# A change to a kernel

A Trainium2 kernel in Tile for eight cores. Each change is traced through the code before it is run; then its result is given, and at the end why.

## The inputs

From the reference program:

~~~python
kernel_name = 'mk_sandwich_d1_jaxref_r8_552990'
~~~

The reference program's inputs, by name, type and shape, before any split over the cores:

~~~text
L0_attn_values: bfloat16 [8, 256, 128]
L0_attn_input_weights: bfloat16 [128, 128]
L0_attn_output_weight: bfloat16 [128, 128]
L0_ffn_centroids: bfloat16 [8, 128]
L0_ffn_ln_g: bfloat16 [8, 128]
L0_ffn_ln_b: bfloat16 [8, 128]
L0_ffn_W1: bfloat16 [8, 128, 512]
L0_ffn_b1: bfloat16 [8, 512]
L0_ffn_W2: bfloat16 [8, 512, 128]
L0_ffn_b2: bfloat16 [8, 128]
~~~

## The kernel

This version passes the check below.

~~~python
import math
import numpy as np
from concourse import bass, mybir
from concourse.libnrt import (
    PhysicalAddress,
    get_dma_mask_from_physical,
    logical_to_physical_core_id,
)
F32 = mybir.dt.float32
F16 = mybir.dt.float16
I32 = mybir.dt.int32
BF16 = mybir.dt.bfloat16
I16 = mybir.dt.int16
AF = mybir.ActivationFunctionType
OP = mybir.AluOpType
AX = mybir.AxisListType
ET = mybir.EngineType
EPS = 1e-5
CORES = ("core_a", "core_b", "hbm")
def input_shard_spec():
    return {"L0_attn_values": (CORES, None, None)}
GAIN = 16.0
def _attn_table():
    stds = np.array([1.0, 2.0, 4.0, 8.0])
    p = np.arange(128)[:, None]
    tab = np.zeros((128, 4, 257), np.float64)
    for j, s in enumerate(stds):
        even = 2 * (p - np.arange(128)[None, :]) + s
        odd = 2 * (p - np.arange(129)[None, :]) + 1 + s
        dist = np.concatenate([even, odd], axis=1)
        tab[:, j, :] = GAIN * np.exp(-0.5 * (dist / s) ** 2) / (s * math.sqrt(2.0 * math.pi))
    return tab.astype(np.float16).reshape(128, 4 * 257)
def kernel(tc, ins, outs):
    nc = tc.nc
    out = outs[0]
    v, s, g, pe = nc.vector, nc.scalar, nc.gpsimd, nc.tensor
    tab_d = nc.inline_tensor(_attn_table(), "gauss")
    engines = {ET.PE, ET.Activation, ET.DVE, ET.Pool, ET.SP}
    with (
        tc.sbuf_pool(name="c", bufs=1) as C,
        tc.psum_pool(name="ps", bufs=1) as PS,
        tc.manual_schedule(engines=engines),
    ):
        def sb(name, shape, dt=F32):
            return C.tile(shape, dt, name=name)
        def ps(name, bank, shape, dt=F32):
            return PS.tile(shape, dt, name=name, tag=f"b{bank}")
        x = sb("x", [128, 2, 128], BF16)
        nc.sync.dma_start(
            out=x[:].rearrange("p t d -> p (t d)"),
            in_=ins["L0_attn_values"][0].rearrange("(p t) d -> p (t d)", t=2),
        )
        win = sb("win", [128, 128], BF16)
        s.dma_start(out=win[:], in_=ins["L0_attn_input_weights"][:, :])
        tab = sb("tab", [128, 4, 257], F16)
        nc.sync.dma_start(out=tab[:].rearrange("p j c -> p (j c)"), in_=tab_d[:, :])
        wout = sb("wout", [128, 128], BF16)
        nc.sync.dma_start(out=wout[:], in_=ins["L0_attn_output_weight"][:, :])
        ones = sb("ones", [128, 128], BF16)
        v.memset(ones[:], 1.0)
        eps_t = {}
        for i, val in enumerate((EPS, EPS * EPS)):
            eps_t[val] = sb(f"eps{i}", [128, 1])
            v.memset(eps_t[val][:], val)
        prm = sb("prm", [128, 4, 128], BF16)
        v.memset(prm[:], 0.0)
        b1 = sb("b1", [128, 512], BF16)
        v.memset(b1[:], 0.0)
        nc.sync.dma_start(out=prm[0:8, 1, :], in_=ins["L0_ffn_ln_g"][:, :])
        w1 = sb("w1", [128, 8, 512], BF16)
        w2 = sb("w2", [128, 8, 4, 128], BF16)
        w1d = ins["L0_ffn_W1"].rearrange("e d f -> d e f")
        w2d = ins["L0_ffn_W2"].rearrange("e (m c) d -> m e (c d)", c=4)
        for h in range(4):
            es = slice(2 * h, 2 * h + 2)
            nc.sync.dma_start(out=w1[:, es, :], in_=w1d[:, es, :])
        for h in range(4):
            es = slice(2 * h, 2 * h + 2)
            nc.sync.dma_start(out=w2[:, es].rearrange("m e c d -> m e (c d)"), in_=w2d[:, es, :])
        warm = sb("warm", [128, 1])
        s.activation(warm[:], ones[:, 0:1], AF.Abs_reciprocal_sqrt)
        ident = sb("ident", [128, 128], BF16)
        g.affine_select(ident[:], ones[:], [[-1, 128]], OP.is_equal, 0.0, base=0, channel_multiplier=1)
        ident16 = sb("ident16", [128, 128], F16)
        g.affine_select(ident16[:], ones[:], [[-1, 128]], OP.is_equal, 0.0, base=0, channel_multiplier=1)
        g.dma_start(out=prm[0:8, 0, :], in_=ins["L0_ffn_centroids"][:, :])
        g.dma_start(out=b1[0:8, :], in_=ins["L0_ffn_b1"][:, :])
        g.dma_start(out=prm[0:8, 2, :], in_=ins["L0_ffn_ln_b"][:, :])
        g.dma_start(out=prm[0:8, 3, :], in_=ins["L0_ffn_b2"][:, :])
        woutp = sb("woutp", [128, 128], BF16)
        g.tensor_copy(
            woutp[:].rearrange("o (j a e) -> o j a e", j=4, a=2),
            wout[:].rearrange("o (a j e) -> o j a e", a=2, j=4),
        )
        cmat = sb("cmat", [128, 128], BF16)
        g.tensor_scalar(cmat[:], ident[:], 1.0, -1.0 / 128, OP.mult, OP.add)
        tri = sb("tri", [128, 128], BF16)
        g.affine_select(tri[:], ones[:], [[1, 128]], OP.is_gt, 0.0, base=0, channel_multiplier=-1)
        base3 = sb("base3", [128, 2, 8], BF16)
        g.iota(base3[:], [[0, 2], [2, 8]], base=0, channel_multiplier=0, allow_small_or_imprecise_dtypes=True)
        first8 = sb("first8", [128, 2, 8])
        g.iota(first8[:], [[0, 2], [-1, 8]], base=8, channel_multiplier=0, allow_small_or_imprecise_dtypes=True)
        code = sb("code", [128, 512], I16)
        g.iota(code[:].rearrange("p (a b) -> p a b", a=8), [[256, 8], [1, 64]], base=0, channel_multiplier=0)
        sel = sb("sel", [128, 8, 64], BF16)
        g.tensor_copy(sel[:], ident[:, 0:8].unsqueeze(2).to_broadcast([128, 8, 64]))
        zj = ps("zj", 7, [128, 4, 128])
        def stats(src, name):
            st = sb(name, [128, 2, 3])
            v.bn_stats(st[:].rearrange("p a b -> p (a b)"), src)
            return st
        def rsqrt(st, name, mul=1.0, eps=EPS):
            r = sb(name, [128, 2])
            s.activation(r[:], st[:, :, 2], AF.Abs_reciprocal_sqrt, bias=eps_t[eps][:], scale=mul / 128)
            return r
        st1 = stats(x[:].rearrange("p t d -> p d t"), "st1")
        xm = sb("xm", [128, 2, 128], F16)
        for t in range(2):
            v.tensor_scalar(xm[:, t], x[:, t], st1[:, t, 1:2], 1.0 / GAIN, OP.subtract, OP.mult)
        r1 = rsqrt(st1, "r1")
        tpw = ps("tpw", 2, [128, 2, 128], BF16)
        pe.transpose(tpw[:, 0, :], win[:], ident[:])
        winT = sb("winT", [128, 128], BF16)
        s.activation(
            winT[:].rearrange("i (j a e) -> i j a e", j=4, a=2),
            tpw[:, 0, :].rearrange("i (a j e) -> i j a e", a=2, j=4),
            AF.Copy,
        )
        xnT = [sb(f"xnT{t}", [128, 128], F16) for t in range(2)]
        tpn = [ps(f"tpn{t}", t, [128, 128], F16) for t in range(2)]
        pe.transpose(tpn[0][:], xm[:, 0, :], ident16[:])
        pe.transpose(tpn[1][:], xm[:, 1, :], ident16[:])
        s.copy(xnT[0][:], tpn[0][:])
        v.tensor_copy(xnT[1][:], tpn[1][:])
        v_ps = [ps(f"v_ps{t}", 3 + t, [128, 128]) for t in range(2)]
        pe.matmul(v_ps[0][:], lhsT=xnT[0][:], rhs=winT[:], start=True, stop=True)
        cc_ps = ps("cc_ps", 1, [128, 5, 8])
        pe.matmul(cc_ps[:, 0, :], lhsT=prm[:, 0, :], rhs=ident[:, 0:8], start=True, stop=True)
        pe.matmul(v_ps[1][:], lhsT=xnT[1][:], rhs=winT[:], start=True, stop=True)
        cTr = sb("cTr", [128, 8], BF16)
        v.tensor_copy(cTr[:], cc_ps[:, 0, :])
        vh = [sb(f"vh{t}", [128, 128], F16) for t in range(2)]
        s.activation(vh[0][:], v_ps[0][:], AF.Copy, scale=r1[:, 0:1])
        v.tensor_scalar(vh[1][:], v_ps[1][:], r1[:, 1:2], None, OP.mult)
        pe.transpose(tpw[:, 1, :], woutp[:], ident[:])
        woutT = sb("woutT", [128, 128], BF16)
        s.copy(woutT[:], tpw[:, 1, :])
        pe.matmul(cc_ps[:, 1, :], lhsT=cmat[:], rhs=cTr[:], start=True, stop=True)
        cT = sb("cT", [128, 2, 8], BF16)
        v.tensor_copy(cT[:, 0, :], cc_ps[:, 1, :])
        v.tensor_tensor(cT[:, 1, :], cc_ps[:, 1, :], cT[:, 0, :], OP.subtract)
        at_ps = [ps(f"at_ps{t}", 5 + t, [128, 128]) for t in range(2)]
        def mix(kb):
            for j in range(4):
                for t in range(2):
                    off = 0 if t == kb else (129 if kb == 0 else 128)
                    pe.matmul(
                        at_ps[t][32 * j : 32 * j + 32, :],
                        lhsT=vh[kb][:, 32 * j : 32 * j + 32],
                        rhs=tab[:, j, off : off + 128],
                        start=kb == 0, stop=kb == 1, tile_position=(0, 32 * j), skip_group_check=True,
                    )
        mix(0)
        mix(1)
        ah = [sb(f"ah{t}", [128, 128], F16) for t in range(2)]
        v.tensor_copy(ah[0][:], at_ps[0][:])
        s.copy(ah[1][:], at_ps[1][:])
        w1v = w1[:].rearrange("d e (m c) -> d e c m", c=4)
        b1v = b1[:].rearrange("e (m c) -> e c m", c=4)
        h_ps, hps = {}, {}
        def onehot(e, n):
            return ident[:, e : e + 1].to_broadcast([128, n])
        def bias_b(pair):
            if pair < 3:
                hp = ps(f"h_ps{pair}", (3, 4, 2)[pair], [128, 4, 2, 64])
                h_ps[pair] = [hp[:, f] for f in range(4)]
                hps[pair] = hp
            else:
                hp = hps[3] = ps("h_ps3", 1, [128, 2, 2, 64])
                h_ps[pair] = [hp[:, 0], hp[:, 1]] + [zj[:, 2 + f].rearrange("p (i c) -> p i c", i=2) for f in range(2)]
            for f in range(4):
                pe.matmul(
                    h_ps[pair][f], lhsT=b1v[:, f, :],
                    rhs=ident[:, 2 * pair : 2 * pair + 2].unsqueeze(2).to_broadcast([128, 2, 64]),
                    start=f == 0 or (pair == 3 and f == 2), stop=False, skip_group_check=True,
                )
        def bias_l(pair):
            for i in range(2):
                e = 2 * pair + i
                for f in range(4):
                    pe.matmul(
                        h_ps[pair][f][:, i], lhsT=w1v[:, e, f, :], rhs=bTh[:, e : e + 1].to_broadcast([128, 64]),
                        start=False, stop=False, skip_group_check=True,
                    )
        for i in range(2):
            pe.matmul(cc_ps[:, 2, :], lhsT=woutp[:], rhs=cT[:, i, :], start=i == 0, stop=i == 1)
        wc = sb("wc", [128, 8], F16)
        v.tensor_copy(wc[:], cc_ps[:, 2, :])
        bias_b(0)
        a_ps = ps("a_ps", 0, [128, 2, 128])
        for t in range(2):
            pe.matmul(a_ps[:, t], lhsT=ah[t][:], rhs=woutT[:], start=True, stop=True)
        l1_ps = ps("l1_ps", 5, [128, 2, 8])
        for t in range(2):
            for i in range(2):
                pe.matmul(l1_ps[:, t, :], lhsT=xnT[t][:], rhs=cT[:, i, :], start=i == 0, stop=i == 1)
        l2_ps = ps("l2_ps", 6, [128, 2, 8])
        for t in range(2):
            pe.matmul(l2_ps[:, t, :], lhsT=ah[t][:], rhs=wc[:], start=True, stop=True)
        for i in range(2):
            pe.matmul(cc_ps[:, 3 + i, :], lhsT=prm[:, 1 + i, :], rhs=ident[:, 0:8], start=True, stop=True)
        l1 = sb("l1", [128, 2, 8])
        s.activation(l1[:], l1_ps[:], AF.Copy, scale=GAIN)
        l2 = sb("l2", [128, 2, 8])
        s.copy(l2[:], l2_ps[:])
        st2 = stats(a_ps[:].rearrange("p t d -> p d t"), "st2")
        bTh = sb("bTh", [128, 8], BF16)
        s.copy(bTh[:], cc_ps[:, 4, :])
        ra = rsqrt(st2, "ra")
        gbT = sb("gbT", [128, 2, 8])
        s.copy(gbT[:], cc_ps[:, 3:5, :])
        gT, bT = gbT[:, 0, :], gbT[:, 1, :]
        bias_b(1)
        bias_l(0)
        bb_ps = ps("bb_ps", 6, [128, 4, 128])
        for b in range(4):
            pe.matmul(bb_ps[:, b], lhsT=sel[:, 2 * b : 2 * b + 2, :], rhs=prm[:, 3, :], start=b == 0, stop=True, skip_group_check=True)
        b2b = sb("b2b", [128, 4, 128])
        s.copy(b2b[:], bb_ps[:])
        bias_l(1)
        lg = sb("lg", [128, 2, 8])
        g.tensor_tensor(lg[:], l2[:], ra[:].unsqueeze(2).to_broadcast([128, 2, 8]), OP.mult)
        g.tensor_tensor(lg[:], lg[:], l1[:], OP.add)
        x2p = sb("x2p", [128, 2, 128])
        for t in range(2):
            v.scalar_tensor_tensor(x2p[:, t], a_ps[:, t], ra[:, t : t + 1], x[:, t], OP.mult, OP.add)
        mx = sb("mx", [128, 2])
        v.tensor_reduce(mx[:], lg[:], AX.X, OP.max)
        ge = sb("ge", [128, 2, 8], BF16)
        v.tensor_tensor(ge[:], lg[:], mx[:].unsqueeze(2).to_broadcast([128, 2, 8]), OP.is_ge)
        rk_ps = ps("rk_ps", 5, [128, 2, 8])
        cnt_ps = zj[:, 0, 0:8]
        pe.matmul(rk_ps[:], lhsT=ones[:], rhs=base3[:], start=True, stop=False, skip_group_check=True)
        pe.matmul(rk_ps[:, 0:2, :], lhsT=tri[:], rhs=ge[:], start=False, stop=False, skip_group_check=True)
        pe.matmul(rk_ps[:, 1, :], lhsT=ones[:, 0:128], rhs=ge[:, 0, :], start=False, stop=True, skip_group_check=True)
        for t in range(2):
            pe.matmul(cnt_ps, lhsT=ones[:, 0:128], rhs=ge[:, t, :], start=t == 0, stop=t == 1)
        st3 = stats(x2p[:].rearrange("p t d -> p d t"), "st3")
        rx = rsqrt(st3, "rx", 1.0 + EPS, EPS * EPS)
        nm3 = sb("nm3", [128, 2])
        g.tensor_scalar(nm3[:], st3[:, :, 1], -1.0, 0.0, OP.mult, OP.add)
        tk = sb("tk", [128, 2, 128], BF16)
        xc = sb("xc", [128, 128])
        sl = sb("sl", [128, 2, 8])
        slot = sb("slot", [128, 2])
        v.tensor_tensor(sl[:], rk_ps[:], ge[:], OP.mult)
        v.tensor_scalar(xc[:], x2p[:, 0], st3[:, 0, 1:2], None, OP.subtract)
        v.tensor_reduce(slot[:], sl[:], AX.X, OP.add)
        s.activation(tk[:, 0], xc[:], AF.Copy, scale=rx[:, 0:1])
        g.tensor_scalar(tk[:, 1], x2p[:, 1], nm3[:, 1:2], rx[:, 1:2], OP.add, OP.mult)
        P = sb("P", [128, 2, 512], BF16)
        for t in range(2):
            v.tensor_scalar(P[:, t], code[:], slot[:, t : t + 1], None, OP.is_equal)
        rt = rsqrt(st3, "rt")
        fl = sb("fl", [128, 2])
        flag = sb("flag", [128, 1], I32)
        v.tensor_reduce(fl[:, 0:1], cnt_ps, AX.X, OP.max)
        v.tensor_reduce(fl[:, 1:2], cnt_ps, AX.X, OP.add)
        v.tensor_scalar(fl[:, 0:1], fl[:, 0:1], 64.0, None, OP.is_gt)
        v.scalar_tensor_tensor(flag[:], fl[:, 1:2], 256.0, fl[:, 0:1], OP.not_equal, OP.add)
        bias_b(2)
        bias_l(2)
        bias_b(3)
        bias_l(3)
        xs_ps = [ps(f"xs_ps{i}", 5 * i, [128, 4, 64]) for i in range(2)]
        for t in range(2):
            for i in range(2):
                pe.matmul(xs_ps[i][:].rearrange("p a b -> p (a b)"), lhsT=tk[:, t], rhs=P[:, t, 256 * i : 256 * i + 256], start=t == 0, stop=t == 1)
        xs = sb("xs", [128, 8, 64], BF16)
        for i in range(4):
            es, ls = slice(2 * i, 2 * i + 2), slice(2 * (i % 2), 2 * (i % 2) + 2)
            v.tensor_tensor(xs[:, es], xs_ps[i // 2][:, ls], gT[:, es].unsqueeze(2).to_broadcast([128, 2, 64]), OP.mult)
        S = [sb(f"S{t}", [128, 4, 128], BF16) for t in range(2)]
        S_ps = ps("S_ps", 6, [128, 2, 4, 128], BF16)
        for t in range(2):
            for b in range(4):
                pe.transpose(S_ps[:, t, b], P[:, t, 128 * b : 128 * b + 128], ident[:])
        s.copy(S[0][:], S_ps[:, 0])
        tr = sb("tr", [128, 2, 128], BF16)
        for t in range(2):
            g.tensor_scalar(tr[:, t], x2p[:, t], nm3[:, t : t + 1], rt[:, t : t + 1], OP.add, OP.mult)
        x2 = sb("x2", [128, 2, 128])
        mr = sb("mr", [128, 2])
        g.tensor_tensor(mr[:], st2[:, :, 1], ra[:], OP.mult)
        g.tensor_scalar(mr[:], mr[:], -1.0, 0.0, OP.mult, OP.add)
        for t in range(2):
            g.tensor_scalar(x2[:, t], x2p[:, t], mr[:, t : t + 1], 1.0, OP.add, OP.mult)
        h = sb("h", [128, 4, 4, 2, 64], BF16)
        y_ps = [ps(f"y_ps{i}", (0, 5, 3, 4)[i], [128, 128]) for i in range(4)]
        y = sb("y", [128, 4, 128], BF16)
        for e in range(8):
            for f in range(4):
                pe.matmul(h_ps[e // 2][f][:, e % 2], lhsT=w1v[:, e, f, :], rhs=xs[:, e, :], start=False, stop=True, skip_group_check=True)
        def h_src(b, lo, hi):
            if b < 3:
                return hps[b][:, lo:hi]
            return hps[3][:] if lo == 0 else zj[:, 2:4].rearrange("p f (i c) -> p f i c", i=2)
        def relu_act(b, lo=0, hi=4):
            s.activation(h[:, b, lo:hi], h_src(b, lo, hi), AF.Relu)
        def relu_dve(b, lo=0, hi=4):
            v.tensor_scalar(h[:, b, lo:hi], h_src(b, lo, hi), 0.0, None, OP.max)
        relu_act(0, 0, 2)
        relu_act(0, 2, 4)
        relu_dve(1)
        relu_act(2)
        relu_dve(3, 0, 2)
        relu_act(3, 2, 4)
        s.copy(S[1][:], S_ps[:, 1])
        for b in range(4):
            for f in range(4):
                for i in range(2):
                    e = 2 * b + i
                    pe.matmul(
                        y_ps[b][64 * i : 64 * i + 64, :], lhsT=h[:, b, f, i, :], rhs=w2[:, e, f, :],
                        start=f == 0, stop=f == 3, tile_position=(0, 64 * i), skip_group_check=True,
                    )
        for t in range(2):
            pe.matmul(zj[:, t], lhsT=ident[:], rhs=tr[:, t], start=t == 0, stop=False, skip_group_check=True)
        for b in range(4):
            v.tensor_tensor(y[:, b], y_ps[b][:], b2b[:, b], OP.add)
        z_ps = zj[:, 0:2]
        for b in range(4):
            for t in range(2):
                pe.matmul(z_ps[:, t], lhsT=S[t][:, b, :], rhs=y[:, b], start=False, stop=t == 1 and b == 3, skip_group_check=True)
        over = nc.values_load(flag[0:1, 0:1], engines=[ET.PE, ET.Activation, ET.DVE], min_val=0, max_val=2)
        with tc.If(over != 0):
            cand = sb("cand", [128, 2, 8])
            v.tensor_tensor(cand[:], ge[:], first8[:], OP.mult)
            top = sb("top", [128, 2])
            v.tensor_reduce(top[:], cand[:], AX.X, OP.max)
            one = sb("one", [128, 2, 8])
            v.tensor_tensor(one[:], cand[:], top[:].unsqueeze(2).to_broadcast([128, 2, 8]), OP.is_ge)
            xn_ps = ps("xnf_ps", 0, [128, 2, 128], BF16)
            for t in range(2):
                pe.transpose(xn_ps[:, t, :], tk[:, t, :], ident[:])
            xnf = sb("xnf", [128, 256], BF16)
            s.copy(xnf[:], xn_ps[:].rearrange("p t d -> p (t d)"))
            zf = sb("zf", [128, 2, 128])
            v.tensor_copy(zf[:], tr[:])
            for e in range(8):
                xg = sb(f"xg{e % 2}", [128, 256], BF16)
                s.activation(xg[:], xnf[:], AF.Identity, bias=bT[:, e : e + 1], scale=gT[:, e : e + 1])
                hf = sb(f"hf{e % 2}", [128, 4, 256], BF16)
                for k in range(2):
                    hf_ps = ps(f"hf_ps{e}{k}", 1 + k, [128, 2, 256])
                    for i in range(2):
                        f = 2 * k + i
                        pe.matmul(hf_ps[:, i], lhsT=b1v[:, f, :], rhs=onehot(e, 256), start=i == 0, stop=False, skip_group_check=True)
                        pe.matmul(hf_ps[:, i], lhsT=w1v[:, e, f, :], rhs=xg[:], start=False, stop=True, skip_group_check=True)
                    s.activation(hf[:, 2 * k : 2 * k + 2], hf_ps[:], AF.Relu)
                yf_ps = ps(f"yf_ps{e}", 3, [128, 2, 128])
                for t in range(2):
                    pe.matmul(yf_ps[:, t], lhsT=onehot(e, 128), rhs=prm[:, 3, :], start=t == 0, stop=False, skip_group_check=True)
                    for f in range(4):
                        pe.matmul(yf_ps[:, t], lhsT=hf[:, f, 128 * t : 128 * t + 128], rhs=w2[:, e, f, :], start=False, stop=f == 3, skip_group_check=True)
                for t in range(2):
                    v.scalar_tensor_tensor(zf[:, t], yf_ps[:, t], one[:, t, e : e + 1], zf[:, t], OP.mult, OP.add)
            v.tensor_copy(z_ps[:], zf[:])
        st4 = stats(z_ps[:].rearrange("p t d -> p d t"), "st4")
        rz = rsqrt(st4, "rz")
        u = sb("u", [128, 2, 128])
        res = sb("res", [128, 2, 128], BF16)
        for t in range(2):
            v.tensor_scalar(u[:, t], z_ps[:, t], st4[:, t, 1:2], None, OP.subtract)
        for t in range(2):
            v.scalar_tensor_tensor(res[:, t], u[:, t], rz[:, t : t + 1], x2[:, t], OP.mult, OP.add)
        recv = C.tile([128, 8, 256], BF16, name="recv")
        outv = out.rearrange("r (p t) d -> p r (t d)", t=2)
        s.dma_start(out=outv[:, 0], in_=res[:].rearrange("p t d -> p (t d)"))
        with tc.collective(replica_groups=[list(range(8))], shared_outs=[recv[:]], sems=1) as coll:
            (got,) = coll.sems
            for arm in tc.SwitchCoreId([ET.Pool, ET.SP], n=512):
                rank = arm.logical % 8
                root = logical_to_physical_core_id(arm.logical - rank, arm.node_id_4 & 1, trn_type="TRN2")
                if rank == 0:
                    inc = 0
                    for r in range(1, 8):
                        src = logical_to_physical_core_id(arm.logical + r, arm.node_id_4 & 1, trn_type="TRN2")
                        inc += bin(get_dma_mask_from_physical(src, arm.pa.phys)).count("1")
                    coll.wait_entry_barrier(synchronizes=[recv[:]])
                    coll.wait_inc(got, inc, acquire=[recv[:]])
                    nc.sync.dma_start(out=outv[:, 1:8], in_=recv[:, 1:8])
                else:
                    dst = PhysicalAddress.from_phys(root)
                    coll.remote_dma(
                        recv[:, rank], res[:].rearrange("p t d -> p (t d)"),
                        remote_sem=got, pid=dst.pnc, routing_id=dst.rid,
                        dma_engine_mask=get_dma_mask_from_physical(arm.pa.phys, root),
                    )
~~~

## The check

Each version is built for the chip and then run in the instruction-level simulator with its race detector on. The run must end, and the outputs must be finite and agree with the reference within bounds. A version can fail by a data race, a semaphore race, a deadlock, NaN or inf, wrong values, a read of memory that it has not written, or a refusal by the build. The simulator fills memory that was never written with NaN and refuses most reads of bytes that still belong to an earlier tile. Tile gives a tile its slot at its first write; tiles of one tag take their slots in the order in which the code first writes them, while other ready work may be reordered; a deadlock over slots is found when the kernel is built.

## Change 1, to the kernel above

~~~diff
--- before.py
+++ after.py
@@ -100,6 +100,9 @@
         g.iota(base3[:], [[0, 2], [2, 8]], base=0, channel_multiplier=0, allow_small_or_imprecise_dtypes=True)
         first8 = sb("first8", [128, 2, 8])
         g.iota(first8[:], [[0, 2], [-1, 8]], base=8, channel_multiplier=0, allow_small_or_imprecise_dtypes=True)
+        codeT = sb("codeT", [128, 4])
+        g.iota(codeT[0:64, :], [[512, 4]], base=0, channel_multiplier=1, allow_small_or_imprecise_dtypes=True)
+        g.iota(codeT[64:128, :], [[512, 4]], base=256, channel_multiplier=1, allow_small_or_imprecise_dtypes=True)
         code = sb("code", [128, 512], I16)
         g.iota(code[:].rearrange("p (a b) -> p a b", a=8), [[256, 8], [1, 64]], base=0, channel_multiplier=0)
         sel = sb("sel", [128, 8, 64], BF16)
@@ -239,10 +242,12 @@
         ge = sb("ge", [128, 2, 8], BF16)
         v.tensor_tensor(ge[:], lg[:], mx[:].unsqueeze(2).to_broadcast([128, 2, 8]), OP.is_ge)
         rk_ps = ps("rk_ps", 5, [128, 2, 8])
-        cnt_ps = zj[:, 0, 0:8]
         pe.matmul(rk_ps[:], lhsT=ones[:], rhs=base3[:], start=True, stop=False, skip_group_check=True)
         pe.matmul(rk_ps[:, 0:2, :], lhsT=tri[:], rhs=ge[:], start=False, stop=False, skip_group_check=True)
         pe.matmul(rk_ps[:, 1, :], lhsT=ones[:, 0:128], rhs=ge[:, 0, :], start=False, stop=True, skip_group_check=True)
+        bias_b(2)
+        row_ps = ps("row_ps", 6, [128, 264])
+        cnt_ps = row_ps[:, 256:264]
         for t in range(2):
             pe.matmul(cnt_ps, lhsT=ones[:, 0:128], rhs=ge[:, t, :], start=t == 0, stop=t == 1)
         st3 = stats(x2p[:].rearrange("p t d -> p d t"), "st3")
@@ -256,36 +261,38 @@
         v.tensor_tensor(sl[:], rk_ps[:], ge[:], OP.mult)
         v.tensor_scalar(xc[:], x2p[:, 0], st3[:, 0, 1:2], None, OP.subtract)
         v.tensor_reduce(slot[:], sl[:], AX.X, OP.add)
+        s16 = sb("s16", [128, 2], F16)
+        g.tensor_copy(s16[:], slot[:])
         s.activation(tk[:, 0], xc[:], AF.Copy, scale=rx[:, 0:1])
         g.tensor_scalar(tk[:, 1], x2p[:, 1], nm3[:, 1:2], rx[:, 1:2], OP.add, OP.mult)
         P = sb("P", [128, 2, 512], BF16)
         for t in range(2):
             v.tensor_scalar(P[:, t], code[:], slot[:, t : t + 1], None, OP.is_equal)
+        bias_l(2)
+        for t in range(2):
+            pe.matmul(row_ps[:, 128 * t : 128 * t + 128], lhsT=s16[:, t : t + 1].to_broadcast([128, 128]), rhs=ident16[:], start=False, stop=True, skip_group_check=True)
+        row = sb("row", [128, 264], F16)
+        s.copy(row[:], row_ps[:])
         rt = rsqrt(st3, "rt")
         fl = sb("fl", [128, 2])
         flag = sb("flag", [128, 1], I32)
-        v.tensor_reduce(fl[:, 0:1], cnt_ps, AX.X, OP.max)
-        v.tensor_reduce(fl[:, 1:2], cnt_ps, AX.X, OP.add)
+        v.tensor_reduce(fl[:, 0:1], row[:, 256:264], AX.X, OP.max)
+        v.tensor_reduce(fl[:, 1:2], row[:, 256:264], AX.X, OP.add)
         v.tensor_scalar(fl[:, 0:1], fl[:, 0:1], 64.0, None, OP.is_gt)
         v.scalar_tensor_tensor(flag[:], fl[:, 1:2], 256.0, fl[:, 0:1], OP.not_equal, OP.add)
-        bias_b(2)
-        bias_l(2)
         bias_b(3)
-        bias_l(3)
         xs_ps = [ps(f"xs_ps{i}", 5 * i, [128, 4, 64]) for i in range(2)]
         for t in range(2):
             for i in range(2):
                 pe.matmul(xs_ps[i][:].rearrange("p a b -> p (a b)"), lhsT=tk[:, t], rhs=P[:, t, 256 * i : 256 * i + 256], start=t == 0, stop=t == 1)
+        bias_l(3)
         xs = sb("xs", [128, 8, 64], BF16)
         for i in range(4):
             es, ls = slice(2 * i, 2 * i + 2), slice(2 * (i % 2), 2 * (i % 2) + 2)
             v.tensor_tensor(xs[:, es], xs_ps[i // 2][:, ls], gT[:, es].unsqueeze(2).to_broadcast([128, 2, 64]), OP.mult)
-        S = [sb(f"S{t}", [128, 4, 128], BF16) for t in range(2)]
-        S_ps = ps("S_ps", 6, [128, 2, 4, 128], BF16)
-        for t in range(2):
-            for b in range(4):
-                pe.transpose(S_ps[:, t, b], P[:, t, 128 * b : 128 * b + 128], ident[:])
-        s.copy(S[0][:], S_ps[:, 0])
+        S = sb("S", [128, 4, 256], BF16)
+        for b in range(4):
+            g.tensor_scalar(S[:, b], row[:, 0:256], codeT[:, b : b + 1], None, OP.is_equal)
         tr = sb("tr", [128, 2, 128], BF16)
         for t in range(2):
             g.tensor_scalar(tr[:, t], x2p[:, t], nm3[:, t : t + 1], rt[:, t : t + 1], OP.add, OP.mult)
@@ -309,13 +316,11 @@
             s.activation(h[:, b, lo:hi], h_src(b, lo, hi), AF.Relu)
         def relu_dve(b, lo=0, hi=4):
             v.tensor_scalar(h[:, b, lo:hi], h_src(b, lo, hi), 0.0, None, OP.max)
-        relu_act(0, 0, 2)
-        relu_act(0, 2, 4)
+        relu_act(0)
         relu_dve(1)
         relu_act(2)
         relu_dve(3, 0, 2)
         relu_act(3, 2, 4)
-        s.copy(S[1][:], S_ps[:, 1])
         for b in range(4):
             for f in range(4):
                 for i in range(2):
@@ -331,7 +336,7 @@
         z_ps = zj[:, 0:2]
         for b in range(4):
             for t in range(2):
-                pe.matmul(z_ps[:, t], lhsT=S[t][:, b, :], rhs=y[:, b], start=False, stop=t == 1 and b == 3, skip_group_check=True)
+                pe.matmul(z_ps[:, t], lhsT=S[:, b, 128 * t : 128 * t + 128], rhs=y[:, b], start=False, stop=t == 1 and b == 3, skip_group_check=True)
         over = nc.values_load(flag[0:1, 0:1], engines=[ET.PE, ET.Activation, ET.DVE], min_val=0, max_val=2)
         with tc.If(over != 0):
             cand = sb("cand", [128, 2, 8])
~~~

### Trace

1. Hunks in order.
   - (a) New `codeT` [128,4] fp32, filled by two `g.iota` on partitions 0:64 and 64:128.
   - (b) `cnt_ps` leaves `zj` (bank 7) for `row_ps[:, 256:264]` in bank 6; `bias_b(2)` moves up to before the count matmuls.
   - (c) New `s16` (F16, Pool), two matmuls into `row_ps[:, 0:256]`, a ScalarE copy to `row` F16 [128,264].
   - (d) `fl` reduces read `row`, not PSUM.
   - (e) `bias_l(2)` comes before the row matmuls; `bias_l(3)` goes after the `xs_ps` matmuls.
   - (f) `S_ps`, eight transposes and both `s.copy(S[..])` are removed; `S` [128,4,256] BF16 is made by four `g.tensor_scalar`.
   - (g) `relu_act(0)` in one piece. (h) The `z_ps` matmuls take `S[:, b, 128*t:...]`.

2. `codeT` values. The former S came from transposing `P[:, t, 128*b + q]`, where `code` column 128b+q holds 256·a + c with a = 2b + q//64, c = q%64. That is 512b + 256·(q//64) + q%64. For q=0, b=0 it is 0; q=63, b=1 gives 575; q=64, b=0 gives 256; q=127, b=3 gives 1855. New: lower half 512b + p gives 0 and 575. Upper half is 256 + 512b + p with p counted from the start of the slice: p=0 gives 256, p=63, b=3 gives 1855. Does `channel_multiplier` count from the slice start? Counting from the start makes every value agree, while absolute counting would give 320 at q=64. The Trainium skill does not say which, and no other iota in the kernel starts off partition 0. The base of 256 fits slice-relative counting; this stays a small residue.

3. Who holds bank 6 before `row_ps`? The order of tag b6 is `at_ps1`, `l2_ps`, `bb_ps`, `row_ps`. `bb_ps` is read by `s.copy(b2b[:], bb_ps[:])`, which precedes on ScalarE and needs only the bb matmuls. The first write of `row_ps` is the count matmul, later on TensorE. No cycle: that copy waits on nothing printed after it. `row_ps` is 264·4 = 1056 bytes, inside one 2 KiB bank.

4. Written bits in bank 6. The t=0 count matmul has `start=True`: bits of the whole bank are cleared on all four quadrants, and columns 256:264 are overwritten and set. The t=1 matmul adds there. The row matmuls have `start=False`; do they add onto stale `bb_ps` data? The Trainium skill's PSUM page says `first_mm` clears the whole 2 KiB bank over the written quadrants and a later matmul overwrites where the bit is clear. Columns 0:128 and 128:256 are clear, each is written once, so both are overwritten. No start in bank 6 falls between. The counts survive.

5. Contents of `row`. The matmul computes sum over k of s16[k,t]·ident16[k,n] = s16[n,t], the same on every output row m. So row[q, 128t+n] = slot[n,t]. Both operands are F16, the stationary one a step-0 broadcast of the kind `onehot` already forms. Precision: `base3` holds 2e, summed over 128 rows gives 256e; the rank is at most 255; the top is 7·256+255 = 2047, an integer exact in F16 (limit 2048). With ties the sum can reach about 9208, may round but not overflow; then the total count is not 256 and `flag` sends z to the fallback. Counts are at most 256 each, exact in F16.

6. Is `S` the same matrix? S[q,b,128t+n] = (slot[n,t] == codeT[q,b]), and the transpose held P[n,t,128b+q] = (code == slot). With step 2 they agree. In the final matmul `lhsT=S[:, b, 128t:128t+128]` is 128 slots by 128 tokens, against y[:, b] with slots on partitions. Shapes hold for b=0,t=0 (columns 0:128) and b=3,t=1 (128:256).

7. Engine legality. `g.tensor_scalar` reads `row` and `codeT`, both SBUF, and writes SBUF; the ban on GpSimd in PSUM is not touched. `g.tensor_copy(s16, slot)` is SBUF to SBUF. Is a single-op `is_equal` with a pointer scalar allowed on Pool? The kernel shows Pool tensor_scalar with pointer scalars, and `is_equal` with op2 None only on VectorE; nothing printed refuses it. `row` is wholly written (0:128, 128:256, 256:264) before the copy.

8. Circular waits among in-order queues. DVE: `sl`, `xc`, `slot`, `P`, then `fl`, which waits for `row`. ACT: `rx`, `tk[0]`, `row` copy, `rt`. Pool: `nm3`, `s16`, `tk[1]`. PE: rk, bias_b(2), counts, bias_l(2), row, bias_b(3), xs. Row needs s16, which needs slot, which needs `rk_ps` and `ge` and stands on DVE behind `xc`, which needs `st3`; none needs anything after `row`. `tk[0]` precedes the copy and needs `rx` and `xc`. `xs_ps1` in bank 5 waits for `sl`, already passed. The chain closes without a loop.

9. Moved bias groups. `bias_b(2)` takes bank 2, whose `tpw` was last read by `s.copy(woutT...)` far earlier. `bias_l(2)` needs `bTh`, written earlier. `bias_b(3)` starts banks 1 and 7; `cc_ps` was last read by the `gbT` copy. Between it and `bias_l(3)` only banks 0 and 5 are started, so bits in 1 and 7 stand. `zj` now has its first write in `bias_b(3)`; columns 0:1 are written only by the `tr` matmuls with `start=True` at t=0, after the h matmuls, when columns 2:3 need no more accumulation.

10. Removed blocks. S_ps copies took with them only waits for S; the new S carries its own dependence from Pool to PE. The fallback reads `ge`, `tk`, `tr`, `first8`, all still written. `relu_act(0)` covers `hps[0][:, 0:4]`, the shape `relu_act(2)` uses.

11. Weighing: no fault follows from the steps. The riskiest new access is the `start=False` row write in bank 6, closed by the count matmul's `start=True` in the same bank and quadrants. The residues are the iota's partition origin, which would give wrong values, and the Pool comparison, which the build might refuse. The forecast is a pass.

Verdict before the run: it passes the check (chance of passing: 82 in 100).

### Result

The version passed the check.

## Why change 1 passed

A near version read memory that it had not written, or went out of bounds:

~~~text
concourse.bass_interp.WorkerFailure: Worker process crashed during simulation: 1 (exit code 1), 2 (exit code 1), 3 (exit code 1), 4 (exit code 1), 5 (exit code 1), 6 (exit code 1), 7 (exit code 1), 8 (exit code 1)
Worker 1 raised RuntimeError: Attempt to read data for psum tensor row_ps_300 (id: 18) accessed memory that's potentially conflicting with
- bb_ps_266 (line 47, id: 15)
(The other workers' errors are in this exception's `raised`, and on stderr.)
~~~

From that version to this one:

~~~diff
--- before.py
+++ after.py
@@ -269,4 +269,7 @@
         for t in range(2):
             v.tensor_scalar(P[:, t], code[:], slot[:, t : t + 1], None, OP.is_equal)
+        bias_l(2)
+        for t in range(2):
+            pe.matmul(row_ps[:, 128 * t : 128 * t + 128], lhsT=s16[:, t : t + 1].to_broadcast([128, 128]), rhs=ident16[:], start=False, stop=True, skip_group_check=True)
         row = sb("row", [128, 264], F16)
         s.copy(row[:], row_ps[:])
@@ -278,7 +281,4 @@
         v.tensor_scalar(fl[:, 0:1], fl[:, 0:1], 64.0, None, OP.is_gt)
         v.scalar_tensor_tensor(flag[:], fl[:, 1:2], 256.0, fl[:, 0:1], OP.not_equal, OP.add)
-        bias_l(2)
-        for t in range(2):
-            pe.matmul(row_ps[:, 128 * t : 128 * t + 128], lhsT=s16[:, t : t + 1].to_broadcast([128, 128]), rhs=ident16[:], start=False, stop=True, skip_group_check=True)
         bias_b(3)
         xs_ps = [ps(f"xs_ps{i}", 5 * i, [128, 4, 64]) for i in range(2)]
~~~

The place most easily broken is the order in which `row_ps` is filled and read. Here the two matmuls that write `row_ps[:, 128 * t : 128 * t + 128]` are traced before `s.copy(row[:], row_ps[:])`, so Tile makes the copy wait for all of columns 0:264.

The near version puts those matmuls after the copy. Only the count matmuls, columns 256:264, had then been written under the name `row_ps`; columns 0:256 still belonged to the earlier tile of tag b6. The message says so: a read of `row_ps_300` is "potentially conflicting with" `bb_ps_266`. It does not name the instruction, but that `s.copy` is the only read of `row_ps` in the code. Tile orders a read after writes already traced, not after later ones; the message shows the effect.

The values hold by the PSUM page of the Trainium skill: the t=0 count matmul, `start=t == 0`, clears the written bits of the whole 2 KiB bank over the four quadrants it writes, so the row matmuls with `start=False` overwrite the `bb_ps` data. The run gave correct values, which also fits `codeT` running 512b + 256·(q//64) + q%64. Nothing was run on a chip.

The trace in hindsight. The forecast was right. Steps 4 and 5 decided the values, and step 7 closed the near version's fault: "`row` is wholly written (0:128, 128:256, 256:264) before the copy". It gave this one sentence, which says `row` where `row_ps` is meant, and did not quote the order of the lines.

One clause of step 9 is false: columns 0 and 1 of `zj` are not written only by the `tr` matmuls, since the `z_ps` matmuls add to them with `start=False` and the fallback's `v.tensor_copy(z_ps[:], zf[:])` overwrites them. Its conclusion stands, because all of these come after the h matmuls.

Step 2 left open whether `channel_multiplier` counts from the slice start, and step 7 whether Pool takes `is_equal` with a pointer scalar. The build settles the second for this simulator. The correct values settle the first only where the fallback is not entered, because the fallback overwrites `z_ps`. The tie bound in step 5, 1792 + 29·256 − 8 = 9208 for the largest sum, belongs to the fallback path; whether these inputs enter it is not shown.

To carry over. When a PSUM tile is filled in pieces by separate matmuls, check that every piece is written in the code before the first read that spans them, and that a `start=True` write of that tile, in the same bank and quadrants, precedes the pieces written with `start=False`.
